# A change to a kernel

A Trainium2 kernel in raw Bass. Each change is traced through the code before it is run; then its result is given, and at the end why.

## The inputs

The reference program's inputs, by name, type and shape:

~~~text
x: float32 [32, 32, 512]
ctx_1024: float32 [32, 257, 512]
mask_1x1xSxS2_bk0: bool [1, 1, 32, 257]
L0_xattn_Wq: float32 [512, 512]
L0_xattn_bq: float32 [512]
L0_xattn_Wk: float32 [512, 512]
L0_xattn_bk: float32 [512]
L0_xattn_Wv: float32 [512, 512]
L0_xattn_bv: float32 [512]
L0_attn_u: float32 [512, 16]
L0_attn_v: float32 [512, 16]
L0_attn_decay_logit: float32 [16]
L0_attn_alpha_logit: float32 [16]
L0_attn_k_base_gate_logit: float32 []
L0_attn_k_base_kernel: float32 [4]
L0_attn_proj_w: float32 [512, 512]
L0_attn_proj_b: float32 [512]
L0_attn_norm1_w: float32 [512]
L0_attn_norm2_w: float32 [512]
L0_attn_mlp_w1: float32 [512, 2048]
L0_attn_mlp_b1: float32 [2048]
L0_attn_mlp_w2: float32 [2048, 512]
L0_attn_mlp_b2: float32 [512]
L0_ffn_Wq: float32 [512, 512]
L0_ffn_Wk: float32 [512, 512]
L0_ffn_Wv: float32 [512, 512]
L0_ffn_Wo: float32 [512, 512]
L0_ffn_g1: float32 [512]
L0_ffn_b1: float32 [512]
L0_ffn_g2: float32 [512]
L0_ffn_b2: float32 [512]
L0_ffn_Wg: float32 [512, 8]
L0_ffn_W1: float32 [8, 512, 256]
L0_ffn_W2: float32 [8, 256, 512]
L1_xattn_wq: float32 [512, 512]
L1_xattn_wk: float32 [512, 512]
L1_xattn_wv: float32 [512, 512]
L1_xattn_wo_w: float32 [512, 512]
L1_xattn_wo_b: float32 [512]
L1_attn_Wq: float32 [512, 512]
L1_attn_bq: float32 [512]
L1_attn_Wk: float32 [512, 512]
L1_attn_bk: float32 [512]
L1_attn_Wv: float32 [512, 512]
L1_attn_bv: float32 [512]
L1_attn_Wo: float32 [512, 512]
L1_attn_bo: float32 [512]
L1_attn_J_attn: float32 [16, 32, 32]
L1_attn_lambda_attn: float32 []
L1_ffn_router_w: float32 [512, 8]
L1_ffn_w1: float32 [8, 512, 512]
L1_ffn_w2: float32 [8, 512, 512]
L1_ffn_shared_gate_up: float32 [512, 1024]
L1_ffn_shared_down: float32 [512, 512]
L1_ffn_shared_gate_w: float32 [512, 1]
~~~

## The kernel

This version passes the check below. Parts that the changes do not touch are left out, as marked.

~~~python
from contextlib import ExitStack
import numpy as np
import concourse.bass as bass
from concourse import mybir
ALU = mybir.AluOpType
ACT = mybir.ActivationFunctionType
AX_X = mybir.AxisListType.X
F32 = mybir.dt.float32
F32R = mybir.dt.float32r
U8 = mybir.dt.uint8
U32 = mybir.dt.uint32
I32 = mybir.dt.int32
P = 128
D = 512
C = D // P
BATCH, SEQ = 32, 32
TOK = BATCH * SEQ
T = TOK // P
PB = P // SEQ
G = TOK // 512
TG = T // G
KEYS = 257
KT = 2
HEADS, DK = 16, 32
HG = 4
R = 16
E = 8
NW = 2
NCT, NCK = 7, 5
NC4 = 2
NVR = 2
NR = 2
NCL = (C - 1) * BATCH + P
NTMP = 4
# ... lines 35 to 40 stand in the diff
SCL = {"decay": (0, R), "alpha": (R, R), "gate": (2 * R, 1), "kern": (2 * R + 1, 4), "lam": (2 * R + 5, 1)}
NSCL = 2 * R + 6
SML = {"uv": (0, 2 * R)}
NSML = 2 * R
SPL = {"wg": (0, E), "router": (E, E + 1), "bk0": (2 * E + 1, 1)}
# ... lines 46 to 49 left out
NCON = 7 * P + E * E + PB + 1
def constants():
    con = np.zeros((P, NCON), np.float32)
    j, i = np.meshgrid(np.arange(P), np.arange(P), indexing="ij")
    same = (j // SEQ) == (i // SEQ)
# ... lines 55 to 59 left out
    con[:, 6 * P:7 * P] = np.where(k > q, -1e30, 0.0)
    e, f = np.meshgrid(np.arange(E), np.arange(E), indexing="ij")
    con[:, 7 * P:7 * P + E * E] = (f < e).astype(np.float32).reshape(1, -1)
    con[:, -1 - PB:-1] = (np.arange(P)[:, None] // SEQ) == np.arange(PB)
    con[:, -1] = np.arange(P) % SEQ
# ... lines 65 to 70 stand in the diff
    con[:, 0:P] = k < m
    con[:, P:2 * P] = 1.0
    con[:, 2 * P:2 * P + T] = P * np.arange(T)
    con[:, 2 * P + T:] = np.arange(NT)
    return con
# ... lines 76 to 91 stand in the diff
class Jobs:
    def __init__(self):
        self.ready, self.bank, self.drain, self.frees, self.last, self.hi = {}, {}, {}, {}, {}, {}
        self.at, self.count, self.owner = 0, {"act": 0, "dve": 0}, [None] * 8
    def add(self, key, drain, banks=1, unit=None, split=False, at=None):
        self.at = self.at + -self.at % banks if at is None else at
        b = self.at % 8
        before = [self.owner[x] for x in range(b, b + banks) if self.owner[x] is not None]
        need = {}
        for k in before:
            eng, n = self.drain[k]
            need[eng] = max(need.get(eng, 0), n)
        self.frees[key] = need
        for x in range(b, b + banks):
            self.owner[x] = key
        self.at = (b + banks) % 8
        self.bank[key] = b
        self.ready[key] = len(self.ready) + 1
        self.count[drain] += 1
        self.drain[key] = (drain, self.count[drain])
        if split:
            assert drain == "dve"
            self.hi[key] = len(self.hi) + 1
        if unit is not None:
            self.last[unit] = self.ready[key]
def plan():
    J = Jobs()
# ... lines 119 to 127 left out
    def features(name, eng, unit, g, split=False):
# ... lines 129 to 135 left out
    def rows(name):
# ... lines 137 to 230 left out
        if t >= 1:
            J.add(("o5", t - 1), "dve", banks=4, split=True)
    turn(lambda t: J.add(("x5", t), "dve", unit="4.o"), "t8", lambda g: features(("sg",), "act", "5.gate", g))
    rows("rrow")
    for m in range(C):
# ... lines 236 to 244 stand in the diff
            J.add(("m1", i), "act", unit=f"6.w1.{i}")
        if i + 1 < NT:
            J.add(("xt", i + 1), "dve", split=True)
        if i >= 1:
# ... lines 249 to 258 stand in the diff
            return stack.enter_context(nc.sbuf_tensor(name, shape, dt))
        def sem(name):
            return stack.enter_context(nc.semaphore(name))
        X = sb("X", [P, T, D])
        H = sb("H", [P, T, D])
        h_at = nc.sbuf_base - 4 * T * D
        pool_area = sb("pool_area", [P, 4 * 4096])
# ... lines 266 to 283 left out
        T1, B1 = (T1h, T1l), (B1h, B1l)
        W = sb("W", [P, NW, C, D])
        SCP = sb("SCP", [P, NTMP, D])
        clh = nc.alloc_sbuf_tensor_at("clh", [P, NCL], F32R, offset=nc.sbuf_base - 4 * 2 * D)
        cll = nc.alloc_sbuf_tensor_at("cll", [P, NCL], F32R, offset=nc.sbuf_base - 4 * D)
        XN = sb("XN", [P, 2, D])
        vec = sb("vec", [P, len(VEC), C])
        row = sb("row", [P, NR, D])
        scl = sb("scl", [P, NSCL])
# ... lines 293 to 298 stand in the diff
        half = sb("half", [P, R])
        bns = sb("bns", [P, 6])
        mv = sb("mv", [P, T, 2])
        ve = sb("ve", [P, T, 3])
        rs = sb("rs", [P, T, 2])
        tiny = sb("tiny", [P, 16, 64])
# ... lines 305 to 308 left out
        PL = sb("PL", [P, 2, PB])
        idx = sb("idx", [P, TOP, T], U32)
        eid = sb("eid", [1, NT], I32)
        PS = stack.enter_context(nc.psum_tensor("PS", [P, 8, 512], F32))
        def area(first, *shape):
            n = int(np.prod(shape))
            v = pool_area[:, first:first + n]
            names = " ".join("abcd"[:len(shape)])
            return v if len(shape) == 1 else v.rearrange(f"p ({names}) -> p {names}", **{k: s for k, s in zip("abcd", shape)})
        A0, A1, A2, A3 = (area(4096 * i, C, TOK) for i in range(4))
        A2t, A3t = (area(4096 * i, T, D) for i in (2, 3))
        XNf = XN[:, :, :].rearrange("p a b -> p (a b)")
# ... lines 321 to 327 stand in the diff
        dis_ = jb[:, :, :].rearrange("p a b -> p (a b)")[:, 0:NDIS]
        ident = cst[:, 0:P]
        convm = cst[:, CON["shift"][0]:CON["shift"][0] + P]
        def con_(name):
            a, n = CON[name]
            return cst[:, a:a + n]
        def d_(name):
            a, n = DIS[name]
            return dis_[:, a:a + n]
# ... lines 337 to 342 left out
            return scl[:, a:a + n]
        def bc(ap, *shape):
            return ap.to_broadcast(shape)
        ready = sem("ready")
# ... lines 347 to 353 stand in the diff
        sel_ready = sem("sel_ready")
        idx_ready = sem("idx_ready")
        eid_ready = sem("eid_ready")
# ... lines 357 to 364 stand in the diff
        w_split = sem("w_split")
        tmp_ready = sem("tmp_ready")
        high = sem("high")
        row_in = [sem(f"row_in{i}") for i in range(NR)]
# ... lines 369 to 419 left out
        tmps = {}
# ... lines 421 to 423 left out
        ring = [key for key in J.hi if key[0] == "h1"]
        silu_done = lambda i: J.drain["m1", i][1]
        y_copied = lambda i: J.drain["m2", i][1]
        def banks(key, n=1):
            b = J.bank[key]
            return PS[:, b, :] if n == 1 else PS[:, b:b + n, :]
# ... lines 430 to 452 left out
        for shape in ([(C, KEYS)] * 2 + [(KT, D)] * 2 + [(C, KT * P)] * NC4 + [(C, KEYS)] * 2 + [(KT, D)] * 2):
# ... lines 454 to 469 left out
        AT = area(2 * 4096, T, P)
        HH = A3t
        def tok(t):
            return slice(t * P, (t + 1) * P)
# ... lines 474 to 492 stand in the diff
        def low_w(u):
            s = slot(u)
            return Wl[:, s, :, :] if s < NW else W6l[:, s - NW, :, :]
        block = stack.enter_context(nc.Block())
        @block.sync
# ... lines 498 to 516 stand in the diff
                sp.dma_start(row[:, i % NR, :], rows[i:i + 1, :].to_broadcast([P, D])).then_inc(row_in[i % NR], 16)
            sp.dma_start(cst[:, :], con).then_inc(cst_in, 16)
            for t in range(T):
                sp.dma_start(X[:, t, :], x[t]).then_inc(x_in[t], 16)
            sp.dma_start(vec[:, :, :], vecs).then_inc(const_in, 16)
# ... lines 522 to 524 left out
            sp.dma_start(sml[:, :, :], small).then_inc(const_in, 16)
            sp.dma_start(sc[:, 0:NSPLW], small2).then_inc(const_in, 16)
            sp.dma_start(jb[:, :, :], jbd).then_inc(const_in, 16)
            for j in range(PB):
                sp.dma_start(mk8[j * SEQ:(j + 1) * SEQ, :], mask).then_inc(const_in, 16)
            load_row(0)
            load_row(1)
            def load_ct(i):
                if i == CT_EARLY:
                    sp.wait_ge(ready, J.ready["q", G - 1, C - 1])
# ... lines 535 to 540 left out
                sp.dma_start(CT[i % NCT], ctx_t[i]).then_inc(ctx_t_in[i % NCT], 16)
            def load_ck(i):
# ... lines 543 to 548 left out
                sp.dma_start(CK[i % NCK][:, 0:KT, :], ctx[i, 0:KT * P, :].rearrange("(k p) d -> p k d", p=P)).then_inc(ctx_in[i % NCK], 16)
            def load_cl(t):
                if t >= 2:
                    sp.wait_ge(ready, J.ready["u", t - 2])
                sp.dma_start(CL[t % 2], ctx[t * PB:(t + 1) * PB, KT * P, :]).then_inc(cl_in[t % 2], 16)
# ... lines 554 to 574 left out
            sp.wait_ge(dve_drained, J.drain["t6", T - 1][1])
            sp.wait_ge(ready, J.ready["h2", 3, G - 1, C - 1])
            sp.dma_start(ctxl, ctx_last).then_inc(last_in, 16)
            sp.wait_ge(ready, J.ready["o2", 3, T - 1, 1])
            for b in range(BATCH):
                if b >= NC4:
                    sp.wait_ge(ct_split, b - NC4 + 2)
                sp.dma_start(CT4[b % NC4], ctx_t[b, :, :, 0:KT * P]).then_inc(ctx4_in[b % NC4], 16)
                if b == 1:
                    sp.wait_ge(act_drained, J.drain["vl",][1])
# ... lines 585 to 592 left out
                if NC4 <= b < NC4 + NT:
                    sp.dma_start(xs_dram[b - NC4], Z).then_inc(zeroed, 16)
            v = BATCH - 1
            sp.wait_ge(ready, J.ready["o4", v - NVR])
            sp.dma_start(vrow[0:1, v % NVR, :], VL[v:v + 1, :]).then_inc(vrow_in[v % NVR], 16)
            for u in range(28, TILE0):
# ... lines 599 to 632 stand in the diff
        def _(pe):
            def wait_banks(key):
                for eng, n in J.frees[key].items():
                    pe.wait_ge(drained[eng], n)
            def wait_unit(name):
                u = UNIT[name]
                pe.wait_ge(w_split, u + 1)
                return high_w(u), low_w(u)
# ... lines 641 to 654 left out
            def feature_major(name, w, src, g, ms=range(C)):
                for m in ms:
                    wait_banks(name + (g, m))
                    for c in range(C):
                        mm = split_product(banks(name + (g, m)), cut(w, slice(None), c, slice(m * P, (m + 1) * P)),
                                           cut(src, slice(None), c, grp(g)), c == 0, c == C - 1)
                    mm.then_inc(ready, 1)
            def token_major(key, w, src, t, chunks=range(C)):
                wait_banks(key)
                for c in chunks:
                    mm = split_product(banks(key), cut(src, slice(None), c, tok(t)), cut(w, slice(None), c, slice(None)),
                                       c == chunks[0], c == chunks[-1])
                mm.then_inc(ready, 1)
            def turn(product, name, first=None, xn=xn):
# ... lines 669 to 672 left out
                for t in range(T - LAG, T):
                    if t == T - TAIL and first is not None:
                        wait((name, TG - 1))
                        first()
                    transpose_tile(name, t, xn, XNB[name])
                wait((name, T - 1))
# ... lines 679 to 695 left out
            def wait(key):
                pe.wait_ge(*after(key))
# ... lines 698 to 903 left out
            for b in range(BATCH + 1):
# ... lines 905 to 940 left out
                if b >= 1:
                    wait(("l4", v))
                    wait(("v4", v, 1))
# ... lines 944 to 958 left out
            wait(("o4", BATCH - 1))
            turn(lambda t: token_major(("x4", t), wo4, T1, t), "t7", lambda: feature_major(("q5",), wait_unit("4.q"), T1, 0))
            feature_major(("q5",), wait_unit("4.q"), T1, 1)
# ... lines 962 to 964 left out
            wait(("k5", G - 1, C - 1))
            for g in range(G):
                for m in range(C):
                    wait_banks(("qj", g, m))
                    nc.tensor.matmul(banks(("qj", g, m)), jb[:, m, :], A2[:, m, grp(g)], start=True, stop=True).then_inc(ready, 1)
# ... lines 970 to 972 left out
            wait(("v5", T - 1))
            wait(("qj", G - 1, C - 1))
# ... lines 975 to 981 left out
            def out5(t):
                wait(("o5", t))
                token_major(("x5", t), wo5, T1, t)
            turn(out5, "t8", lambda: feature_major(("sg",), wait_unit("5.gate"), T1, 0), lambda t: H[:, t, :])
            per_token_rows("rrow", T1, "router")
# ... lines 987 to 993 stand in the diff
            at = banks(("pos",))[:, 0:T * E]
            n_of = banks(("pos",))[:, T * E:T * E + E]
            sel = tiny[:, 5, :]
            nc.tensor.matmul(at, d_("earlier"), sel, start=True, stop=False)
            for t in range(T - 1):
                nc.tensor.matmul(at[:, (t + 1) * E:].rearrange("p (t e) -> p t e", e=E), d_("ones"),
                                 bc(sel[:, t * E:(t + 1) * E].unsqueeze(1), P, T - 1 - t, E), start=False, stop=t == T - 2)
# ... lines 1001 to 1009 stand in the diff
                    mm = nc.tensor.transpose(banks(key)[:, c * P:(c + 1) * P], src[:, c * P:(c + 1) * P], ident)
                mm.then_inc(ready, 1)
            def tile_product(key, unit, pair, i):
                w = wait_unit(unit)
# ... lines 1014 to 1018 left out
            def transpose_in(i):
                pe.wait_ge(xs_in[i % NXS], 16 * (i // NXS + 1))
                transpose_rows(("xt", i), XS[:, i % NXS, :])
            transpose_in(0)
            for i in range(NT + 1):
                if i < NT:
                    wait(("xt", i))
                    tile_product(("m1", i), f"6.w1.{i}", (XTh, XTl), i)
                if i + 1 < NT:
                    transpose_in(i + 1)
                if i >= 1:
                    wait(("mt", i - 1))
                    tile_product(("m2", i - 1), f"6.w2.{i - 1}", (HTh, HTl), i - 1)
# ... lines 1032 to 1041 stand in the diff
            def step(ins):
                own[0] += 1
                ins.then_inc(act_step, 1)
# ... lines 1045 to 1051 stand in the diff
                    act.wait_ge(ready, J.last["5.up"])
                nc.scalar.copy(high_w(u), raw(u)).then_inc(w_high, 1)
            def next_after(name):
                split_high(UNIT[name] + NW)
            def drain_features(name, dst, scale=1.0, groups=range(G)):
                for g in groups:
                    for m in range(C):
                        act.wait_ge(ready, J.ready[name + (g, m)])
                        nc.scalar.activation(dst[:, m, grp(g)], banks(name + (g, m)), ACT.Copy, scale=scale).then_inc(act_drained, 1)
            def drain_rows(name, n):
                for g in range(G):
                    act.wait_ge(ready, J.ready[name, g])
                    nc.scalar.copy(XNf[0:n, grp(g)], banks((name, g))[0:n, :]).then_inc(act_drained, 1)
            def high_transposes(name, t, high_part=T1h):
                act.wait_ge(ready, J.ready[name, t])
                nc.scalar.copy(high_part[:, :, tok(t)], banks((name, t)).rearrange("p (c n) -> p c n", c=C)).then_inc(high, 1)
            def high_scaled(name, t, dst, w, b, before):
                act.wait_ge(ready, J.ready[name, t])
                free = before if t < NTMP else (name, t - NTMP)
                if free is not None:
                    act.wait_ge(dve_drained, J.drain[free][1])
                for c in range(C):
                    step(nc.scalar.activation(SCP[:, t % NTMP, c * P:(c + 1) * P], banks((name, t))[:, c * P:(c + 1) * P], ACT.Identity,
                                              scale=w[:, c:c + 1], bias=0.0 if b is None else b[:, c:c + 1]))
                act.wait_ge(act_step, own[0])
                nc.scalar.copy(dst[:, :, tok(t)], SCP[:, t % NTMP, :].rearrange("p (c n) -> p c n", c=C)).then_inc(high, 1)
            def high_of_tmp(key, i, dst):
                act.wait_ge(tmp_ready, tmps[key])
                nc.scalar.copy(dst, SCP[:, i % NTMP, :].rearrange("p (c n) -> p c n", c=C) if len(dst.shape) == 3 else SCP[:, i % NTMP, :]).then_inc(high, 1)
            def high_after_func(name, func, bias, groups=range(G)):
                keys = [name + (g, m) for g in groups for m in range(C)]
                for i in range(len(keys) + 1):
                    if i < len(keys):
# ... lines 1085 to 1087 left out
                        if n >= NTMP:
                            act.wait_ge(dve_drained, J.drain[ring[n - NTMP]][1])
# ... lines 1090 to 1092 left out
                    if i >= 1:
# ... lines 1094 to 1096 left out
                        nc.scalar.copy(B1h[:, key[-1], grp(key[-2])], SCP[:, n % NTMP, :]).then_inc(high, 1)
                    before = mine
            def high_values(name, v):
                act.wait_ge(ready, J.ready[name, v])
                src = banks((name, v), 4)[:, :, 0:P].rearrange("p j (h q) -> p j h q", h=C)
# ... lines 1102 to 1120 left out
            for t in range(T + 1):
                if t < T:
                    act.wait_ge(bias_ready, soft["s", t])
                    nc.scalar.activation(P1[:, t % 2, :], banks(("s", t))[:, 0:KEYS], ACT.Exp, bias=tiny[:, 2 + t % 2, 0:1],
                                         scale=float(D) ** -0.5, accum_out=tiny[:, 4 + t % 2, 0:1]).then_inc(act_drained, 1)
# ... lines 1126 to 1166 left out
            for t in range(T + 1):
                if t < T:
# ... lines 1169 to 1172 left out
                    nc.scalar.activation(SCP[:, t % 2, :].rearrange("p (l n) -> p l n", l=HG), bk[:, :, 0:P], ACT.Copy,
                                         scale=float(DK) ** -0.5).then_inc(act_drained, 1)
# ... lines 1175 to 1249 left out
            def drain_tanh(n, b, dst, th, g):
                for m in range(C):
                    act.wait_ge(ready, J.ready[n, g, m])
                    step(nc.scalar.activation(dst[:, m, grp(g)], banks((n, g, m)), ACT.Identity, bias=v_(b)[:, m:m + 1]))
                    nc.scalar.activation(th[:, m, grp(g)], banks((n, g, m)), ACT.Tanh, bias=v_(b)[:, m:m + 1]).then_inc(act_drained, 1)
# ... lines 1255 to 1262 left out
            act.wait_ge(zeroed, 16 * NT)
# ... lines 1264 to 1267 left out
            for g in range(G):
                for m in range(C):
                    act.wait_ge(ready, J.ready["qj", g, m])
                    nc.scalar.activation(QJ[:, m, grp(g)], banks(("qj", g, m)), ACT.Copy, scale=tiny[:, 11, 0:1]).then_inc(act_drained, 1)
            next_after("4.v")
            for t in range(T + 1):
                if t < T:
                    act.wait_ge(bias_ready, soft["s5", t])
                    nc.scalar.activation(SCP[:, t % 2, :], SCP[:, t % 2, :], ACT.Exp).then_inc(exp_ready, 1)
# ... lines 1277 to 1280 left out
            def gate_silu(g, ms=range(C)):
                for m in ms:
                    act.wait_ge(ready, J.ready["sg", g, m])
                    nc.scalar.activation(A2[:, m, grp(g)], banks(("sg", g, m)), ACT.Silu).then_inc(act_drained, 1)
            gate_silu(0)
            for t in range(T - TAIL, T):
# ... lines 1287 to 1317 stand in the diff
        @block.gpsimd
        def _(pool):
            def power(name, n=1):
                for t in range(T):
                    pool.wait_ge(base_ready, powers[name, t])
                    nc.gpsimd.tensor_tensor(rs[:, t, 0:n], ve[:, t, 0:n], half[:, 0:n], ALU.pow).then_inc(power_ready, 1)
            def add_row(name, dst, reader, first):
                i = ROW.index(name)
                pool.wait_ge(row_in[i % NR], 16 * (i // NR + 1))
                for t in range(T):
                    pool.wait_ge(reader, first + t + 1)
                    nc.gpsimd.tensor_tensor(dst[:, t, :], dst[:, t, :], r_(name), ALU.add).then_inc(bias_added, 1)
# ... lines 1330 to 1348 left out
            pool.wait_ge(zeroed, 16 * NT)
            pool.wait_ge(idx_ready, 1)
            rows_in = xs_dram.rearrange("i p d -> (i p) d")
            for t in range(T):
# ... lines 1353 to 1366 stand in the diff
            def link(ins):
                steps[0] += 1
                ins.then_inc(dve_step, 1)
                dve.wait_ge(dve_step, steps[0])
# ... lines 1371 to 1387 left out
            def norm(name, job, src, t):
# ... lines 1389 to 1391 left out
                xt = XN[:, t % 2, :]
                if name == "n8":
                    nc.vector.tensor_scalar(H[:, t, :], X[:, t, :], mv[:, t, 0:1], rs[:, t, 0:1],
                                            ALU.subtract, ALU.mult).then_inc(xn_ready, 1)
                elif name == "n3":
                    nc.vector.tensor_scalar(xt, H[:, t, :], rs[:, t, 0:1], None, ALU.mult).then_inc(xn_ready, 1)
                elif name == "n2":
                    link(nc.vector.tensor_scalar(H[:, t, :], X[:, t, :], mv[:, t, 0:1], rs[:, t, 0:1], ALU.subtract, ALU.mult))
                    nc.vector.tensor_scalar(HH[:, t, :], H[:, t, :], rs[:, t, 1:2], None, ALU.mult).then_inc(qk_scaled, 1)
                elif name == "n4":
                    link(nc.vector.tensor_scalar(H[:, t, :], X[:, t, :], mv[:, t, 0:1], rs[:, t, 0:1], ALU.subtract, ALU.mult))
                    nc.vector.tensor_scalar(xt, H[:, t, :], rs[:, t, 1:2], None, ALU.mult).then_inc(xn_ready, 1)
                else:
                    nc.vector.tensor_scalar(xt, src[:, t, :], mv[:, t, 0:1], rs[:, t, 0:1],
                                            ALU.subtract, ALU.mult).then_inc(xn_ready, 1)
            def turn(drain_product, name, job, src, drain_tile, first=None):
                for t in range(T):
# ... lines 1409 to 1411 left out
                    dve.wait_ge(dve_drained, J.drain[done][1])
# ... lines 1413 to 1423 left out
            def split_low(u):
                if u >= len(UNITS):
                    return
                dve.wait_ge(w_high, u + 1)
                nc.vector.tensor_tensor(low_w(u), raw(u), high_w(u).bitcast(F32), ALU.subtract).then_inc(w_split, 1)
            def next_after(name):
                split_low(UNIT[name] + NW)
            def low(key, pair, at, src=None, bias=None):
                dve.wait_ge(high, J.hi[key])
                hi, lo = pair[0][at], pair[1][at]
                src = banks(key) if src is None else src
                if len(hi.shape) == 3:
                    src = src.rearrange("p (c n) -> p c n", c=C)
# ... lines 1437 to 1448 left out
            def low_values(name, v):
                dve.wait_ge(high, J.hi[name, v])
                src = banks((name, v), 4)[:, :, 0:P].rearrange("p j (h q) -> p j h q", h=C)
# ... lines 1452 to 1499 left out
            link(nc.vector.tensor_scalar(dec[:, 2, :], dec[:, 1, :], con_("pos"), None, ALU.mult))
# ... lines 1501 to 1627 left out
            def route(name, cols, renorm):
# ... lines 1629 to 1632 left out
                src = banks((name,))[:, 0:T * cols].rearrange("p (t e) -> p t e", e=cols)
# ... lines 1634 to 1646 left out
                link(nc.vector.tensor_tensor(rank_in[:, 1, :, :], rank_in[:, 1, :, :], bc(con_("before").unsqueeze(1), P, T, E * E), ALU.mult))
# ... lines 1648 to 1662 left out
            def weighted(key, t, e):
                dve.wait_ge(ready, J.ready[key])
                nc.vector.scalar_tensor_tensor(X[:, t, :], banks(key), cw[:, t, e:e + 1], X[:, t, :],
                                               ALU.mult, ALU.add).then_inc(dve_drained, 1)
# ... lines 1667 to 1702 left out
            for b in range(BATCH):
# ... lines 1704 to 1706 left out
                for k in range(KT):
                    dve.wait_ge(ready, J.ready["v4", b, k])
                    nc.vector.tensor_copy(Vb[b % 2][:, k, :], banks(("v4", b, k))).then_inc(dve_drained, 1)
# ... lines 1710 to 1712 left out
                nc.vector.tensor_tensor(S, banks(("s4", b), 4)[:, :, 0:KEYS], bc(mk[:, :].unsqueeze(1), P, C, KEYS), ALU.mult).then_inc(dve_drained, 1)
                dve.wait_ge(dve_drained, J.drain["s4", b][1])
# ... lines 1715 to 1721 left out
                nc.vector.tensor_tensor(S, S, bc(tiny[:, 1, 8:8 + C].unsqueeze(2), P, C, KEYS), ALU.mult).then_inc(prob_ready, 1)
# ... lines 1723 to 1727 left out
            turn(out4_drain, "n7", "t7", X, lambda t: low_transposes("t7", t))
# ... lines 1729 to 1732 left out
            for t in range(T):
                dve.wait_ge(ready, J.ready["v5", t])
                nc.vector.tensor_tensor(A2t[:, t, :], banks(("v5", t)), bias, ALU.add).then_inc(dve_drained, 1)
            next_after("4.v")
            for t in range(T):
                dve.wait_ge(ready, J.ready["s5", t])
                bk = banks(("s5", t), 4)
                nc.vector.scalar_tensor_tensor(SCP[:, t % 2, :].rearrange("p (l n) -> p l n", l=HG), bk[:, :, 0:P], float(DK) ** -0.5,
                                               bc(con_("causal").unsqueeze(1), P, HG, P), ALU.mult, ALU.add).then_inc(dve_drained, 1)
                dve.wait_ge(dve_drained, J.drain["s5", t][1])
# ... lines 1743 to 1750 left out
            turn(out5_drain, "n8", "t8", X, lambda t: low_transposes("t8", t))
            next_after("4.o")
            route("r6", E + 1, False)
            te = lambda row: tiny[:, row, :].rearrange("p (t e) -> p t e", e=E)
# ... lines 1755 to 1761 stand in the diff
            n_of = banks(("pos",))[:, T * E:T * E + E]
            link(nc.vector.tensor_tensor(over, bc(n_of.unsqueeze(2), P, E, T), bc(d_("full").unsqueeze(1), P, E, T), ALU.is_gt))
            link(nc.vector.reduce_sum(tiles, over, AX_X))
            link(nc.vector.tensor_tensor(over, bc(tiles.unsqueeze(1), P, E, E),
                                         con_("before").rearrange("p (e f) -> p e f", f=E), ALU.mult))
            link(nc.vector.reduce_sum(first_tile, over, AX_X))
            nc.vector.scalar_tensor_tensor(place, bc(first_tile.unsqueeze(1), P, T, E), float(P), at,
                                           ALU.mult, ALU.add).then_inc(dve_drained, 1)
            dve.wait_ge(dve_drained, J.drain["pos",][1])
            link(nc.vector.scalar_tensor_tensor(place, place, 1.0, sel, ALU.add, ALU.mult))
            step(nc.vector.reduce_max(last_slot, place, AX_X))
            link(nc.vector.reduce_sum(both, place, AX_X))
            step(nc.vector.tensor_tensor(first_slot, both, last_slot, ALU.subtract))
# ... lines 1775 to 1790 stand in the diff
            for g in range(G):
                for m in range(C):
                    i = g * C + m
                    dve.wait_ge(act_drained, J.drain["sg", g, m][1])
                    dve.wait_ge(ready, J.ready["su", g, m])
                    nc.vector.tensor_tensor(SCP[:, i % NTMP, :], banks(("su", g, m)), A2[:, m, grp(g)], ALU.mult).then_inc(tmp_ready, 1)
                    if i:
# ... lines 1798 to 1808 stand in the diff
                if i >= 1:
                    split_low(TILE0 + 2 * i + 3)
# ... lines 1811 to 1824 stand in the diff
    A = {k: np.asarray(v) for k, v in inp.items()}
    def unit(w):
        return w.reshape(C, P, D).transpose(1, 0, 2)
    mats = [A["L0_xattn_Wq"].T, A["L0_xattn_Wk"], A["L0_xattn_Wv"].T, A["L0_attn_proj_w"].T]
# ... lines 1829 to 1839 left out
    units = np.ascontiguousarray(np.stack([unit(m) for m in mats]))
# ... lines 1841 to 1843 left out
    vecs = np.ascontiguousarray(np.stack(vs).reshape(len(VEC), C, P).transpose(2, 0, 1))
    rows = np.stack([A["L0_xattn_bv"], A["L0_attn_proj_b"], A["L0_attn_mlp_b2"], A["L1_xattn_wo_b"], A["L1_attn_bv"], A["L1_attn_bo"]])
# ... lines 1846 to 1850 left out
    small = np.ascontiguousarray(sm.reshape(C, P, NSML).transpose(1, 0, 2))
    jbd = np.zeros((P, C, P), np.float32)
# ... lines 1853 to 1855 left out
    ctx = A["ctx_1024"]
    arrays = {
        "x_dram": np.ascontiguousarray(A["x"].reshape(T, P, D)),
        "ctx_dram": np.ascontiguousarray(ctx),
        "ctx_t_dram": np.pad(ctx.transpose(0, 2, 1).reshape(BATCH, C, P, KEYS).transpose(0, 2, 1, 3), ((0, 0), (0, 0), (0, 0), (0, 1))),
        "ctx_last_dram": np.ascontiguousarray(ctx[:, KEYS - 1, :].reshape(BATCH, C, P).transpose(2, 1, 0)),
        "mask_dram": np.ascontiguousarray(A["mask_1x1xSxS2_bk0"].reshape(SEQ, KEYS)),
# ... lines 1863 to 1873 stand in the diff
    return r.results[0]["out_dram"].reshape(BATCH, SEQ, D)
~~~

## The check

Each version is built for the chip and then run in the instruction-level simulator with its race detector on. The run must end, and the outputs must be finite and agree with the reference within bounds. A version can fail by a data race, a semaphore race, a deadlock, NaN or inf, wrong values, a read of memory that it has not written, or a refusal by the build. The simulator fills memory that was never written with NaN and refuses most reads of bytes that still belong to an earlier tile.

## Change 1, to the kernel above

~~~diff
--- before.py
+++ after.py
@@ -35,6 +35,7 @@
 TOP = 2
 NT = (TOK * TOP + E * (P - 1)) // P
 NW6 = 4
+NRAW = 5
 NXS, NHS, NYS = 3, 2, 3
 VEC = ["bq0", "norm1", "norm2", "mb10", "mb11", "mb12", "mb13", "g1", "b1", "g2", "b2", "bq5", "bk5"]
 ROW = ["bv0", "proj_b", "mb2", "wo_b", "bv5", "bo5"]
@@ -65,6 +66,13 @@
     return con
 DIS = {"earlier": (0, P), "ones": (P, P), "full": (2 * P, T), "tile": (2 * P + T, NT)}
 NDIS = 2 * P + T + NT
+def dispatch_rows():
+    con = np.zeros((P, TOP * T + NT, 2), np.uint32)
+    for k in range(TOP):
+        for t in range(T):
+            con[:, k * T + t, 0] = k * TOK + t * P + np.arange(P)
+    con[:, TOP * T:, 0] = (TOP * TOK + np.arange(P))[:, None]
+    return con.reshape(P, -1)
 def dispatch_constants():
     con = np.zeros((P, NDIS), np.float32)
     k, m = np.meshgrid(np.arange(P), np.arange(P), indexing="ij")
@@ -76,16 +84,15 @@
 UNITS = (["0.wq", "0.wk", "0.wv", "1.proj"] + [f"1.w{i}.{b}" for b in range(4) for i in (1, 2)]
          + ["2.q", "2.k", "2.v", "2.o"] + [f"2.w{i}.{b}" for b in range(4) for i in (1, 2)]
          + ["3.q", "3.k", "3.v", "3.o", "4.q", "4.k", "4.v", "4.o"]
-         + ["5.gate", "5.up"])
+         + ["5.gate", "5.up", "5.down"])
 TILE0 = len(UNITS)
 def tile_order():
     order = [("w1", 0)]
     for i in range(1, NT):
         order += [("w1", i), ("w2", i - 1)]
     return order + [("w2", NT - 1)]
-UNITS += [f"6.{w}.{i}" for w, i in tile_order()] + ["5.down"]
-DOWN_ROW = TILE0
-EXPERT_ROW = TILE0 + 1
+UNITS += [f"6.{w}.{i}" for w, i in tile_order()] + ["5.down.again"]
+EXPERT_ROW = TILE0
 UNIT = {name: i for i, name in enumerate(UNITS)}
 LAG = 3
 TAIL = 2
@@ -236,9 +243,12 @@
         J.add(("sg", 1, m), "act", unit="5.gate")
         if m == 0:
             J.add(("r6",), "dve")
-    J.add(("pos",), "dve")
+        if m == 2:
+            J.add(("pos",), "dve")
     for g in range(G):
         features(("su",), "dve", "5.up", g, True)
+    for t in range(TG):
+        J.add(("os", t), "dve", unit="5.down")
     J.add(("xt", 0), "dve", split=True)
     for i in range(NT + 1):
         if i < NT:
@@ -249,10 +259,10 @@
             J.add(("m2", i - 1), "act", unit=f"6.w2.{i - 1}")
         if i < NT:
             J.add(("mt", i), "dve", split=True)
-    for t in range(T):
-        J.add(("os", t), "dve", unit="5.down")
+    for t in range(TG, T):
+        J.add(("os", t), "dve", unit="5.down.again")
     return J
-def build(nc, x, ctx, ctx_t, ctx_last, mask, units, vecs, rows, scalars, small, small2, jbd, con, dis, xs_dram, ys_dram, out):
+def build(nc, x, ctx, ctx_t, ctx_last, mask, units, vecs, rows, scalars, small, small2, jbd, con, dis, meta, xs_dram, yt_dram, meta_dram, out):
     J = plan()
     with ExitStack() as stack:
         def sb(name, shape, dt=F32):
@@ -293,6 +303,11 @@
         sml = sb("sml", [P, C, NSML])
         cst = sb("cst", [P, NCON])
         jb = sb("jb", [P, C, P])
+        rest_at = nc.sbuf_base - 4 * C * P + 4 * (NDIS + -NDIS % 8)
+        idx2 = nc.alloc_sbuf_tensor_at("idx2", [P, TOP, T], U32, offset=rest_at)
+        whose = nc.alloc_sbuf_tensor_at("whose", [P, TOP, T, 2], U32, offset=rest_at + 4 * TOP * T)
+        of_slot = nc.alloc_sbuf_tensor_at("of_slot", [P, NT, 2], U32, offset=rest_at + 4 * 3 * TOP * T)
+        assert NDIS + 8 + 3 * TOP * T + 2 * NT <= C * P
         mk8 = sb("mk8", [P, KEYS], U8)
         mk = sb("mk", [P, KEYS])
         nm = sb("nm", [P, KEYS])
@@ -321,7 +336,8 @@
         Hf = H[:, :, :].rearrange("p a b -> p (a b)")
         QJ = Hf.rearrange("p (c t) -> p c t", c=C)
         rank_in = area(3 * 4096, 2, T, E * E)
-        W6 = area(2 * 4096, NW6 - NW, C, D)
+        W6 = area(2 * 4096, 2, C, D)
+        W6s = SCP[:, :, :]
         XS = A3t[:, 0:NXS, :]
         HS = A3t[:, NXS:NXS + NHS, :]
         YS = A3t[:, NXS + NHS:NXS + NHS + NYS, :]
@@ -347,7 +363,15 @@
         act_drained = sem("act_drained")
         dve_drained = sem("dve_drained")
         drained = {"act": act_drained, "dve": dve_drained}
-        w_full = [sem(f"w_full{i}") for i in range(NW6)]
+        w_full = [sem(f"w_full{i}") for i in range(NRAW)]
+        whose_in = sem("whose_in")
+        whose_ready = sem("whose_ready")
+        meta_in = sem("meta_in")
+        meta_zeroed = sem("meta_zeroed")
+        meta_scattered = sem("meta_scattered")
+        of_slot_in = sem("of_slot_in")
+        y_in = [sem(f"y_in{i}") for i in range(T // 2)]
+        x_done = sem("x_done")
         zero_made = sem("zero_made")
         zeroed = sem("zeroed")
         dis_in = sem("dis_in")
@@ -357,8 +381,6 @@
         scattered = sem("scattered")
         xs_in = [sem(f"xs_in{i}") for i in range(NXS)]
         ys_out = [sem(f"ys_out{i}") for i in range(NYS)]
-        gathered = [sem(f"gathered{i}") for i in range(T)]
-        gather_used = sem("gather_used")
         small_high = sem("small_high")
         small_split = sem("small_split")
         w_high = sem("w_high")
@@ -474,19 +496,18 @@
         def grp(g):
             return slice(g * 512, (g + 1) * 512)
         def slot(u):
-            return u % NW if u < TILE0 else (u - TILE0) % NW6
+            return u % NW if u < TILE0 else (u - TILE0 + 1) % NW6
+        def raw_slot(u):
+            return u % NW if u < TILE0 else (u - TILE0 + 1) % NRAW
+        def earlier(u, place):
+            return max((v for v in range(u) if place(v) == place(u)), default=None)
         def fills(u):
-            if u < TILE0:
-                return u // NW + 1
-            k = u - TILE0
-            return k // NW6 + 1 + (TILE0 // NW if k % NW6 < NW else 0)
+            return sum(raw_slot(v) == raw_slot(u) for v in range(u + 1))
         def before_in_slot(u):
-            if u < TILE0 + NW:
-                return u - NW if u >= NW else None
-            return u - NW6 if u >= TILE0 + NW6 else None
+            return earlier(u, slot)
         def raw(u):
-            s = slot(u)
-            return W[:, s, :, :] if s < NW else W6[:, s - NW, :, :]
+            s = raw_slot(u)
+            return W[:, s, :, :] if s < NW else W6[:, s - NW, :, :] if s < NRAW - 1 else W6s
         def high_w(u):
             s = slot(u)
             return Wh[:, s, :, :] if s < NW else W6h[:, s - NW, :, :]
@@ -498,19 +519,19 @@
         def _(sp):
             experts = units[EXPERT_ROW:EXPERT_ROW + 2 * E].rearrange("(e w) p c d -> e w p c d", w=2)
             def load_unit(u):
-                if before_in_slot(u) is not None:
-                    sp.wait_ge(w_split, before_in_slot(u) + 1)
+                if earlier(u, raw_slot) is not None:
+                    sp.wait_ge(w_split, earlier(u, raw_slot) + 1)
                 elif u >= TILE0:
-                    sp.wait_ge(tmp_ready, tmps["su", G - 1, C - 1])
+                    sp.wait_ge(dve_drained, J.drain["su", G - 1, C - 1][1])
                 if u < TILE0:
                     src = units[u]
-                elif UNITS[u] == "5.down":
-                    src = units[DOWN_ROW]
+                elif UNITS[u] == "5.down.again":
+                    src = units[UNIT["5.down"]]
                 else:
                     _, w, i = UNITS[u].split(".")
                     e = sp.value_load(eid[0:1, int(i):int(i) + 1], min_val=0, max_val=E - 1)
                     src = experts[bass.ds(e, 1), int(w[1]) - 1].rearrange("e p c d -> (e p) c d")
-                sp.dma_start(raw(u), src).then_inc(w_full[slot(u)], 16)
+                sp.dma_start(raw(u), src).then_inc(w_full[raw_slot(u)], 16)
             def load_row(i, before=None):
                 if before is not None:
                     sp.wait_ge(bias_added, added[before, T - 1])
@@ -599,34 +620,25 @@
                 load_unit(u)
                 if u == 29:
                     load_row(5, "wo_b")
-            sp.wait_ge(ready, J.ready["qj", G - 1, C - 1])
-            sp.dma_start(dis_, dis).then_inc(dis_in, 16)
-            def load_tile(i):
-                if i < NT:
-                    if i >= NXS:
-                        sp.wait_ge(ready, J.ready["xt", i - NXS])
-                    sp.dma_start(XS[:, i % NXS, :], xs_dram[i]).then_inc(xs_in[i % NXS], 16)
-            def store_tile(i):
-                sp.wait_ge(act_drained, y_copied(i))
-                sp.dma_start(ys_dram[i], YS[:, i % NYS, :]).then_inc(ys_out[i % NYS], 16)
+                if u == TILE0 - 2:
+                    sp.wait_ge(ready, J.ready["qj", G - 1, C - 1])
+                    sp.dma_start(dis_, dis).then_inc(dis_in, 16)
+                    sp.dma_start(whose[:, :, :, :], meta[:, 0:TOP * T * 2].rearrange("p (k t n) -> p k t n", k=TOP, n=2)).then_inc(whose_in, 16)
+                    sp.dma_start(of_slot[:, :, :], meta[:, TOP * T * 2:].rearrange("p (i n) -> p i n", n=2)).then_inc(meta_in, 16)
+                    sp.wait_ge(meta_in, 16)
+                    sp.dma_start(meta_dram.rearrange("p (i n) -> p i n", n=2), of_slot[:, :, :]).then_inc(meta_zeroed, 16)
             sp.wait_ge(eid_ready, 1)
-            for k in range(NW6):
-                load_unit(TILE0 + k)
-            sp.wait_ge(scattered, 16 * TOP * T)
-            for i in range(NXS):
-                load_tile(i)
-            for k in range(NW6, 2 * NW6):
-                load_unit(TILE0 + k)
-            for i in range(NT + 1):
-                if i >= 1:
-                    load_tile(i + NXS - 1)
-                    if TILE0 + 2 * i + 7 < len(UNITS):
-                        load_unit(TILE0 + 2 * i + 7)
-                    store_tile(i - 1)
-                if TILE0 + 2 * i + 8 < len(UNITS):
-                    load_unit(TILE0 + 2 * i + 8)
-            for t in range(T):
-                sp.wait_ge(dve_drained, J.drain["os", t][1])
+            for u in range(TILE0, len(UNITS)):
+                load_unit(u)
+            for n in range(NYS):
+                sp.wait_ge(ys_out[n], 16 * len(range(n, NT, NYS)))
+            sp.wait_ge(w_split, len(UNITS))
+            for t in range(0, T, 2):
+                for k, dst in enumerate((H, A2t)):
+                    src = yt_dram[k * TOK + t * P:k * TOK + (t + 2) * P, :].rearrange("(t p) d -> p t d", p=P)
+                    sp.dma_start(dst[:, t:t + 2, :], src).then_inc(y_in[t // 2], 16)
+            for t in range(T):
+                sp.wait_ge(x_done, TOP * (t + 1))
                 sp.dma_start(out[t], X[:, t, :]).then_inc(stored, 16)
             sp.wait_ge(stored, 16 * T)
         @block.tensor
@@ -987,7 +999,7 @@
             w = wait_unit("5.gate")
             feature_major(("sg",), w, T1, 1, [0])
             per_token("r6", "rrow", E + 1)
-            feature_major(("sg",), w, T1, 1, range(1, C))
+            feature_major(("sg",), w, T1, 1, [1, 2])
             pe.wait_ge(sel_ready, 1)
             pe.wait_ge(dis_in, 16)
             wait_banks(("pos",))
@@ -1001,9 +1013,16 @@
             for t in range(T):
                 mm = nc.tensor.matmul(n_of, d_("ones"), sel[:, t * E:(t + 1) * E], start=t == 0, stop=t == T - 1)
             mm.then_inc(ready, 1)
+            feature_major(("sg",), w, T1, 1, [3])
             w = wait_unit("5.up")
             for g in range(G):
                 feature_major(("su",), w, T1, g)
+            def shared_out(unit, tokens):
+                w = wait_unit(unit)
+                for t in tokens:
+                    wait(("su", t // TG, C - 1))
+                    token_major(("os", t), w, B1, t)
+            shared_out("5.down", range(TG))
             def transpose_rows(key, src):
                 wait_banks(key)
                 for c in range(C):
@@ -1032,10 +1051,7 @@
                 if i < NT:
                     wait(("m1", i))
                     transpose_rows(("mt", i), HS[:, i % NHS, :])
-            w = wait_unit("5.down")
-            for t in range(T):
-                wait(("su", t // TG, C - 1))
-                token_major(("os", t), w, B1, t)
+            shared_out("5.down.again", range(TG, T))
         @block.scalar
         def _(act):
             own = [0]
@@ -1045,7 +1061,7 @@
             def split_high(u):
                 if u >= len(UNITS):
                     return
-                act.wait_ge(w_full[slot(u)], 16 * fills(u))
+                act.wait_ge(w_full[raw_slot(u)], 16 * fills(u))
                 if before_in_slot(u) is not None:
                     act.wait_ge(ready, J.last[UNITS[before_in_slot(u)]])
                 elif u >= TILE0:
@@ -1287,31 +1303,46 @@
                 high_transposes("t8", t)
             next_after("4.o")
             drain_rows("rrow", E + 1)
-            gate_silu(1)
+            gate_silu(1, [0])
             act.wait_ge(bias_ready, soft["r6"])
             nc.scalar.activation(tiny[:, 6, :], tiny[:, 6, :], ACT.Exp).then_inc(exp_ready, 1)
             nc.scalar.activation(tiny[:, 12, 0:T], tiny[:, 12, 0:T], ACT.Exp, scale=-1.0).then_inc(exp_ready, 1)
+            gate_silu(1, range(1, C))
+            next_after("5.gate")
             for g in range(G):
                 for m in range(C):
                     high_of_tmp(("su", g, m), g * C + m, B1h[:, m, grp(g)])
-            for k in range(NW6):
+            def load_tile(i):
+                if i < NT:
+                    nc.scalar.dma_start(XS[:, i % NXS, :], xs_dram[i]).then_inc(xs_in[i % NXS], 16)
+            act.wait_ge(scattered, 16 * TOP * T)
+            for i in range(NXS):
+                load_tile(i)
+            for k in range(2):
                 split_high(TILE0 + k)
             def high_tile(key, dst, i):
                 act.wait_ge(ready, J.ready[key])
                 nc.scalar.copy(dst[:, i % 2, :], banks(key)).then_inc(high, 1)
             high_tile(("xt", 0), XTh, 0)
+            load_tile(NXS)
+            for k in range(2, NW6):
+                split_high(TILE0 + k)
             for i in range(NT + 1):
                 if i < NT:
                     act.wait_ge(ready, J.ready["m1", i])
                     nc.scalar.activation(HS[:, i % NHS, :], banks(("m1", i)), ACT.Silu).then_inc(act_drained, 1)
                 if i + 1 < NT:
                     high_tile(("xt", i + 1), XTh, i + 1)
+                    load_tile(i + 1 + NXS)
                 if i >= 1:
                     split_high(TILE0 + 2 * i + 3)
                     act.wait_ge(ready, J.ready["m2", i - 1])
                     if i - 1 >= NYS:
                         act.wait_ge(ys_out[(i - 1) % NYS], 16 * ((i - 1) // NYS))
-                    nc.scalar.copy(YS[:, (i - 1) % NYS, :], banks(("m2", i - 1))).then_inc(act_drained, 1)
+                    elif i == 1:
+                        act.wait_ge(of_slot_in, 16)
+                    nc.scalar.activation(YS[:, (i - 1) % NYS, :], banks(("m2", i - 1)), ACT.Copy,
+                                         scale=of_slot[:, i - 1, 1:2].bitcast(F32)).then_inc(act_drained, 1)
                 if i < NT:
                     high_tile(("mt", i), HTh, i)
                     split_high(TILE0 + 2 * i + 4)
@@ -1353,14 +1384,20 @@
                 for k in range(TOP):
                     nc.gpsimd.indirect_dma_start(rows_in, bass.IndirectOffsetOnAxis(idx[:, k, t:t + 1], 0),
                                                  H[:, t, :], None).then_inc(scattered, 16)
-            rows_out = ys_dram.rearrange("i p d -> (i p) d")
-            for n in range(NYS):
-                pool.wait_ge(ys_out[n], 16 * len(range(n, NT, NYS)))
-            for n in range(TOP * T):
-                if n >= T:
-                    pool.wait_ge(gather_used, n - T + 1)
-                nc.gpsimd.indirect_dma_start(H[:, n % T, :], None, rows_out,
-                                             bass.IndirectOffsetOnAxis(idx[:, n % TOP, n // TOP:n // TOP + 1], 0)).then_inc(gathered[n % T], 16)
+            slots = meta_dram.rearrange("p (i n) -> (p i) n", n=2)
+            pool.wait_ge(meta_zeroed, 16)
+            pool.wait_ge(whose_ready, 1)
+            for t in range(T):
+                for k in range(TOP):
+                    nc.gpsimd.indirect_dma_start(slots, bass.IndirectOffsetOnAxis(idx2[:, k, t:t + 1], 0),
+                                                 whose[:, k, t, :], None).then_inc(meta_scattered, 16)
+            pool.wait_ge(meta_scattered, 16 * TOP * T)
+            nc.gpsimd.dma_start(of_slot[:, :, :], meta_dram.rearrange("p (i n) -> p i n", n=2)).then_inc(of_slot_in, 16)
+            pool.wait_ge(of_slot_in, 16)
+            for i in range(NT):
+                pool.wait_ge(act_drained, y_copied(i))
+                nc.gpsimd.indirect_dma_start(yt_dram, bass.IndirectOffsetOnAxis(of_slot[:, i, 0:1], 0),
+                                             YS[:, i % NYS, :], None).then_inc(ys_out[i % NYS], 16)
         @block.vector
         def _(dve):
             steps = [0]
@@ -1755,7 +1792,7 @@
             sel, place, over, one = te(5), te(2), te(3), te(7)
             tiles, first_tile, end_tile = (tiny[:, 4, i * E:(i + 1) * E] for i in range(3))
             last_slot, both, first_slot = (tiny[:, 8, i * T:(i + 1) * T] for i in range(3))
-            slot_w = [tiny[:, 9, k * T:(k + 1) * T] for k in range(TOP)]
+            part_of, cell = tiny[:, 9, 0:TOP * T], tiny[:, 10, 0:TOP * T]
             dve.wait_ge(dis_in, 16)
             dve.wait_ge(ready, J.ready["pos",])
             at = banks(("pos",))[:, 0:T * E].rearrange("p (t e) -> p t e", e=E)
@@ -1775,16 +1812,27 @@
             step(nc.vector.tensor_scalar(idx[:, 1, :], last_slot, 1.0, None, ALU.subtract))
             fence()
             nc.vector.tensor_scalar(idx[:, 0, :], first_slot, 1.0, None, ALU.subtract).then_inc(idx_ready, 1)
+            dve.wait_ge(idx_ready, 1)
             link(nc.vector.tensor_tensor(end_tile, tiles, first_tile, ALU.add))
             past = rank_in[0:1, 1, :, :].rearrange("p t n -> p (t n)")[:, 0:NT * E].rearrange("p (i e) -> p i e", e=E)
             link(nc.vector.tensor_tensor(past, bc(d_("tile")[0:1].unsqueeze(2), 1, NT, E), bc(end_tile[0:1].unsqueeze(1), 1, NT, E), ALU.is_ge))
             e_of = rank_in[0:1, 0, 0, 0:NT]
             link(nc.vector.reduce_sum(e_of, past, AX_X))
             nc.vector.tensor_scalar(eid[:, :], e_of, float(E - 1), None, ALU.min).then_inc(eid_ready, 1)
+            dve.wait_ge(whose_in, 16)
             for k, at_ in enumerate((first_slot, last_slot)):
                 link(nc.vector.tensor_tensor(one, place, bc(at_.unsqueeze(2), P, T, E), ALU.is_equal))
                 link(nc.vector.tensor_tensor(one, one, cw[:, :, 0:E], ALU.mult))
-                link(nc.vector.reduce_sum(slot_w[k], one, AX_X))
+                link(nc.vector.reduce_sum(whose[:, k, :, 1].bitcast(F32), one, AX_X))
+            ix = idx[:, :, :].rearrange("p k t -> p (k t)")
+            link(nc.vector.tensor_scalar(part_of, ix, 1.0 / P, None, ALU.mult))
+            reached = pool_area[:, 3 * 4096:3 * 4096 + TOP * T * NT].rearrange("p (s i) -> p s i", i=NT)
+            link(nc.vector.tensor_tensor(reached, bc(part_of.unsqueeze(2), P, TOP * T, NT),
+                                         bc(d_("tile").unsqueeze(1), P, TOP * T, NT), ALU.is_ge))
+            link(nc.vector.reduce_sum(cell, reached, AX_X))
+            link(nc.vector.tensor_scalar(cell, cell, 1.0, float(1 - NT * P), ALU.subtract, ALU.mult))
+            nc.vector.scalar_tensor_tensor(idx2[:, :, :].rearrange("p k t -> p (k t)"), ix, float(NT), cell,
+                                           ALU.mult, ALU.add).then_inc(whose_ready, 1)
             dve.wait_ge(exp_ready, exps["sig"])
             link(nc.vector.tensor_scalar(tiny[:, 12, 0:T], tiny[:, 12, 0:T], 1.0, None, ALU.add))
             link(nc.vector.reciprocal(cw[:, :, E], tiny[:, 12, 0:T]))
@@ -1798,11 +1846,17 @@
                         gp, mp = divmod(i - 1, C)
                         low_tmp(("su", gp, mp), B1, (A_, mp, grp(gp)), i - 1)
             low_tmp(("su", G - 1, C - 1), B1, (A_, C - 1, grp(G - 1)), G * C - 1)
-            for k in range(NW6):
-                split_low(TILE0 + k)
             def low_tile(key, pair, i):
                 low(key, pair, (A_, i % 2, A_))
+            split_low(TILE0)
+            for t in range(2):
+                weighted(("os", t), t, E)
+            split_low(TILE0 + 1)
+            for t in range(2, TG):
+                weighted(("os", t), t, E)
             low_tile(("xt", 0), (XTh, XTl), 0)
+            for k in range(2, NW6):
+                split_low(TILE0 + k)
             for i in range(NT + 1):
                 if i + 1 < NT:
                     low_tile(("xt", i + 1), (XTh, XTl), i + 1)
@@ -1811,14 +1865,16 @@
                 if i < NT:
                     low_tile(("mt", i), (HTh, HTl), i)
                     split_low(TILE0 + 2 * i + 4)
-            for t in range(T):
-                for k in range(TOP):
-                    n = TOP * t + k
-                    dve.wait_ge(gathered[n % T], 16 * (n // T + 1))
-                    nc.vector.scalar_tensor_tensor(X[:, t, :], H[:, n % T, :], slot_w[k][:, t:t + 1], X[:, t, :],
-                                                   ALU.mult, ALU.add).then_inc(gather_used, 1)
-                    dve.wait_ge(gather_used, n + 1)
+            for t in range(TG, T):
                 weighted(("os", t), t, E)
+            for t in range(T):
+                dve.wait_ge(y_in[t // 2], 16 * TOP)
+                for k, src in enumerate((H, A2t)):
+                    if k:
+                        dve.wait_ge(x_done, TOP * t + k)
+                    elif t == 0:
+                        dve.wait_ge(dve_drained, J.drain["os", T - 1][1])
+                    nc.vector.tensor_tensor(X[:, t, :], X[:, t, :], src[:, t, :], ALU.add).then_inc(x_done, 1)
 def kernel(**inp):
     import concourse.bacc as _bacc
     from concourse.bass_utils import run_bass_kernel_spmd as _run
@@ -1863,11 +1919,12 @@
         "units_dram": units, "vecs_dram": vecs, "rows_dram": rows, "scalars_dram": scalars, "small_dram": small,
         "small_split_dram": np.pad(spl, ((0, 0), (0, NSPLW - C * NSPL))),
         "jbd_dram": jbd, "con_dram": constants(),
-        "dis_dram": dispatch_constants(),
+        "dis_dram": dispatch_constants(), "meta_in_dram": dispatch_rows(),
     }
     nc = _bacc.Bacc("TRN2", target_bir_lowering=False, num_devices=1)
     args = [nc.dram_tensor(k, v.shape, mybir.dt.from_np(v.dtype), kind="ExternalInput").ap() for k, v in arrays.items()]
-    args += [nc.dram_tensor(k, (NT, P, D), F32, kind="Internal").ap() for k in ("xs_dram", "ys_dram")]
+    for name, shape, dt in (("xs_dram", (NT, P, D), F32), ("yt_dram", (TOP * TOK + P, D), F32), ("meta_dram", (P, NT * 2), U32)):
+        args.append(nc.dram_tensor(name, shape, dt, kind="Internal").ap())
     args.append(nc.dram_tensor("out_dram", (T, P, D), F32, kind="ExternalOutput").ap())
     build(nc, *args)
     r = _run(nc, [arrays], core_ids=[0])
~~~

### Trace

1. The hunks in order.
- Constants: `NRAW = 5`, and `dispatch_rows`, a U32 table of shape P by (TOP*T+NT)*2.
- UNITS: "5.down" moves before `TILE0`, "5.down.again" goes last, `EXPERT_ROW = TILE0`.
- `plan`: `pos` moves after sg(1,2); os 0..3 come before xt 0 and os 4..7 come last.
- SBUF: `idx2`, `whose`, `of_slot` sit behind the dispatch constants in `jb`; `W6s` is SCP.
- Semaphores: `w_full` has five, and new ones cover meta, `y_in` and `x_done`; the gather ones go.
- `slot`, `raw_slot`, `earlier`, `fills`, `raw` are rewritten.
- Sync: loads, meta copies, final y loads, output stores.
- Tensor: the `sg`/`pos` order and a split `shared_out`.
- Scalar: `next_after("5.gate")`, XS loads, a scaled YS copy.
- GpSimd: meta scatter, then a scatter of YS into `yt_dram`.
- Vector: slot arithmetic, split order, early os drains, final adds.
- Host: the matching arrays.

2. Unit numbers. 4+8+4+8+8+3 gives `TILE0` = 35, with 5.gate 32, 5.up 33, 5.down 34. NT = 3064//128 = 23, so 46 tile units run from 35 to 80, and 5.down.again is 81; `len(UNITS)` = 82. Slots: u=34 takes slot 0 and raw 0; 35 takes 1 and 1; 36 takes 2 and 2; 37 takes 3 and 3; 38 takes slot 0, raw 4; 39 takes slot 1, raw 0; 40 takes slot 2, raw 1. EXPERT_ROW 35 is the first row after 5.down.

3. Can raw 4 overwrite SCP too early? Load 38 has no earlier holder, and loads from 36 on wait `dve_drained` for the last `su`. That drain belongs to `low_tmp`, which follows ACT's `high`, so the temporaries have been read. Raw 2 and 3 lie over A2, whose last reader, the `su` multiply, comes before the same drain. These reuses close.

4. Meta arithmetic. For slot s = 128i+p, `part_of` is s/128, `cell` becomes i*(1-23*128), and `idx2` = 23s + i - 2944i = 23p+i. That is the row of `(p i) n`. For s=0 it is 0; for s=2943 (i=22, p=127) it is 2943. The largest intermediate is 67689, below 2^24. Unused rows keep destination 2048+p and weight 0, and `yt_dram` has 2176 rows, so the bounds hold. The 2048 token rows are each written, since every token has two slots.

5. Does `reached` (368 floats at 3*4096) collide with XS tile 0? ACT issues `load_tile(0)` only after `high_of_tmp` for every `su`. Those wait on `tmp_ready`, incremented by Vector after the linked `reached` work. Ordered. The later XS loads follow `ready` of the transpose that read the slot: `load_tile(3)` comes after xt 0, `load_tile(i+4)` after xt i+1.

6. The added 5.down split, scalar side. `next_after("5.gate")` calls `split_high(UNIT["5.gate"] + NW)`, that is 34. It waits `w_full[0]`, writes `high_w(34)`, and `w_high` becomes 35. The tensor side then runs `shared_out("5.down", range(TG))`, whose `wait_unit` does `pe.wait_ge(w_split, u + 1)`, i.e. 35.

7. Which Vector line calls `split_low(34)`? Previously 34 was `TILE0` and came from the removed `for k in range(NW6): split_low(TILE0 + k)`. The earlier `next_after("4.o")` gives 31+2 = 33. After it, the printed lines run `route`, the slot work, the hunk ending at `reciprocal` (line 1790), then the `su` loop up to line 1797 and the hunk from 1798. The new lines begin with `split_low(TILE0)`, which is 35. The hunk's added lines hold no `next_after("5.gate")`. Could an unprinted unchanged line supply it? In the passing version such a call would have split unit 34 twice, once there and once as `TILE0`, raising `w_split` past its unit numbering. So none is to be expected, and unit 34 has no low split.

8. Counts with 34 absent. After `split_low(33)`, `w_split` is 34. Load 35 waits 33+1 = 34 and goes. ACT raises `w_high` to 36, and `split_low(35)` (which waits 36) takes `w_split` to 35. PE's wait for 5.down is met by the increment for unit 35. It then multiplies with `Wl` slot 0, still holding the low part of unit 32 (5.gate). That is finite but the wrong low part, so os 0..3 lose accuracy.

9. Does the run stop early? From here, after `split_low(v)` the count is v rather than v+1. m1 at i=0 wants 36, met by `split_low(36)`. Load 43 (raw 4, earlier 38) wants 39, met by `split_low(39)` at the end of i=0. In trips 1 to 22, m2 for i-1 is unit 35+2i and wants 36+2i; Vector has done units through 37+2i by the end of trip i-1. The last, m2 for 22, is unit 80 and wants 81. At i=12, unit 59 wants 60 and units through 61 are done. The tile loop therefore advances despite the deficit.

10. The end. The last split is unit 81: in trip i=22 the call `split_low(35+44+4)` is 83, beyond the list; unit 81 comes from trip 21 (35+42+4). After it `w_split` stands at 81, and no further increment exists. PE's `shared_out("5.down.again", ...)` waits for 82. The sync queue's `sp.wait_ge(w_split, len(UNITS))` also waits for 82. Vector waits for `ready` of os 4. All three stay blocked for ever.

11. Remaining places. `x_done` in the final adds is consistent: tile t waits 2t+1 before its second add, and the store waits 2(t+1). H and A2t are loaded after all `ys_out`; these lines are never reached, since the wait of step 10 stands ahead.

12. Weighing. The stale low weights of step 8 would be wrong values, but the run must end before outputs can be compared, and `w_split` is one short on every schedule. The forecast is a hang, with the tensor and sync queues waiting for `w_split` of 82 at a count of 81.

Verdict before the run: it deadlocks (chance of passing: 4 in 100).

### Result

The version failed with a data race.

~~~text
RaceCondition: Single-core race (core 0)
WRITE(yt_dram) without proper synchronization with prior op WRITE(yt_dram) that updates ys_out1 to 48, but this WRITE only waited on ys_out1 >= 32. Both are SDMA packets (numbered per (queue, engine) ring, over the whole run, in the order their producers registered them): prior is packet #40 on SWDGE queue 0 (qPoolDynamic) engine 12; current is packet #42 on SWDGE queue 0 (qPoolDynamic) engine 12: same ring (engine 12), but no packet from #40 up to (not including) #42 carries DMB or WB, and a bit on the later packet itself orders nothing before it. Remedy: DMB or WB on the earlier packet (or o [cut]
Prior Instruction I-17084 :  PL DMACopy out=[dt.float32@yt_dram_set:[[512, 2176], [1, 512]]] in=[dt.float32@pool_area_set+15360:[[16384, 128], [1, 512]], dt.uint32@of_slot_64_set+14:[[46, 128], [1, 1]], R[Pool_last_index_17082]] queue=qPoolDynamic mode=Copy oob_is_err=True cce_op=AluOpType.bypass single_packet=False ant_dge_precooked=False  update:S[ys_out1]+=16
Current Instruction I-17092 :  PL DMACopy out=[dt.float32@yt_dram_set:[[512, 2176], [1, 512]]] in=[dt.float32@pool_area_set+14848:[[16384, 128], [1, 512]], dt.uint32@of_slot_64_set+18:[[46, 128], [1, 1]], R[Pool_last_index_17090]] queue=qPoolDynamic mode=Copy oob_is_err=True cce_op=AluOpType.bypass single_packet=False ant_dge_precooked=False  update:S[ys_out0]+=16
~~~

## Trying a fix

The message sets two scatters into `yt_dram` against each other. The prior one updates `ys_out1` to 48 and reads `of_slot` at +14, so it is i=7; the current one reads at +18 and updates `ys_out0`, so it is i=9. The message is cut within its remedy. `dispatch_rows` gives every unused slot destination `TOP * TOK + np.arange(P)`, with no term for the tile. Two partly empty tiles therefore both write row 2048+p. The copy for i=7 waited for `ys_out1` of 32, the end of i=4; nothing waits for 48 before i=9 is issued, and one ring does not order two writes. Step 4 checked bounds only. A repair can order these writes or give each (p, i) its own spare row; separate rows need no wait and keep the scatters free. Steps 7 to 10 also hold: Vector never splits unit 34, so `w_split` ends at 81. That is mended too.

~~~diff
--- before.py
+++ after.py
@@ -72,5 +72,5 @@
         for t in range(T):
             con[:, k * T + t, 0] = k * TOK + t * P + np.arange(P)
-    con[:, TOP * T:, 0] = (TOP * TOK + np.arange(P))[:, None]
+    con[:, TOP * T:, 0] = TOP * TOK + P * np.arange(NT) + np.arange(P)[:, None]
     return con.reshape(P, -1)
 def dispatch_constants():
@@ -1849,4 +1849,5 @@
             def low_tile(key, pair, i):
                 low(key, pair, (A_, i % 2, A_))
+            next_after("5.gate")
             split_low(TILE0)
             for t in range(2):
@@ -1924,5 +1925,5 @@
     nc = _bacc.Bacc("TRN2", target_bir_lowering=False, num_devices=1)
     args = [nc.dram_tensor(k, v.shape, mybir.dt.from_np(v.dtype), kind="ExternalInput").ap() for k, v in arrays.items()]
-    for name, shape, dt in (("xs_dram", (NT, P, D), F32), ("yt_dram", (TOP * TOK + P, D), F32), ("meta_dram", (P, NT * 2), U32)):
+    for name, shape, dt in (("xs_dram", (NT, P, D), F32), ("yt_dram", (TOP * TOK + NT * P, D), F32), ("meta_dram", (P, NT * 2), U32)):
         args.append(nc.dram_tensor(name, shape, dt, kind="Internal").ap())
     args.append(nc.dram_tensor("out_dram", (T, P, D), F32, kind="ExternalOutput").ap())
~~~

Spare destinations become 2048+128i+p, at most 4991, inside the 4992 rows; token rows stay unique, so no two scatters share a row. The final loads read only rows below 2048. `next_after("5.gate")` waits for `w_high` of 35, which ACT gives before its `su` copies, and brings `w_split` to 82 at the end. The `w_split` waits then regain their intended unit. The remaining risk is a further fault in the final loads or adds, which no run has reached. Chance of passing: 84 in 100.

The patched version passed the check.

The run confirms that the version with both mends passes, and the final loads and adds with it; it was not run on a chip. The patch cures the race and gives up only 22 * P more spare rows. No run tested the added split alone, and "Vector never splits unit 34" rests partly on left-out lines. "Step 4 checked bounds only" is false: it also worked out `idx2`. The split could stand after `reciprocal` too.

## Why change 1 failed

Writes by index that can be in flight together need different rows or something that orders them, such as a wait between them: the Trainium skill's DMA page says that on one queue a later DMA can complete before an earlier one has finished writing. Before the change each tile was stored to its own `ys_dram[i]`.

The second rule: every unit needs its own low split, since `w_split` is a count that stands for unit numbers. Before the change number 34 was the first tile unit, and the removed loop from `TILE0`, then 34, split it; the change gave that number to 5.down and left no printed line to split it.

On a chip this overlap would harm nothing: the loads read `yt_dram` rows 0 to 2047 only, so by the code the spare rows are never read. Only the checker objects to it.

The trace in hindsight. Step 4 stopped short: each of its figures is right, but it did not ask enough. For the spare rows it went no further than "the bounds hold", testing range but not whether two tiles name one row. `[:, None]` without a term in i, and a `yt_dram` of only P spare rows, showed the clash. For `yt_dram`, step 11 then looked only at the order of the reads after `ys_out`, and no step asked what orders one scatter against the next.

Steps 6 to 10 recount correctly, and the patched version adds `next_after("5.gate")` on Vector, which is `split_low(34)`. So the missing split was a second fault by the code; the hang itself was not seen in a run. Step 12 ranked it first, although it blocks only after the tile loop, while the scatters of tiles 7 and 9 come inside it.

To carry over. When stores to separate tile regions become scatters by index, check that spare destinations differ between scatters that can be in flight together, not only that they are in bounds. Rank a race inside a loop ahead of a hang after it.
